# A change to a kernel

A Trainium2 kernel in raw Bass. Each change is traced through the code before it is run; then its result is given, and at the end why.

## The inputs

From the reference program:

~~~python
kernel_name = 'mk_adaln_attn_ffn_d1_seqx_r8_0d0b8c'
~~~

The reference program's inputs, by name, type and shape:

~~~text
x: float32 [64, 32, 512]
itok_B_0_15: int32 [64]
condB_codebook: float32 [64]
L0_cond_weights: float32 [16, 32, 32]
L0_attn_Wq: float32 [512, 4096]
L0_attn_bq: float32 [4096]
L0_attn_Wk: float32 [512, 4096]
L0_attn_bk: float32 [4096]
L0_attn_Wv: float32 [512, 4096]
L0_attn_bv: float32 [4096]
L0_attn_Wo: float32 [4096, 512]
L0_attn_bo: float32 [512]
L0_attn_gq: float32 [4096]
L0_attn_gk: float32 [4096]
L0_cond2_weight: float32 [512, 512]
L0_cond2_scale_log: float32 [512, 4, 1]
L0_cond2_lora_A: float32 [64, 512]
L0_cond2_lora_B: float32 [512, 64]
L0_ffn_A: float32 [8, 16, 512]
L0_ffn_B: float32 [8, 512, 16]
L0_ffn_Wr: float32 [8, 512]
L0_ffn_br: float32 [8]
~~~

## The kernel

This version passes the check below. Parts that the changes do not touch are left out, as marked.

~~~python
from contextlib import ExitStack
import concourse.bass as bass
from concourse import mybir
F32 = mybir.dt.float32
F32R = mybir.dt.float32r
I32 = mybir.dt.int32
ALU = mybir.AluOpType
ACT = mybir.ActivationFunctionType
AX = mybir.AxisListType.X
P = 128
B, C, D = 64, 32, 512
KI = D // P
TOK = B * C
HALF = TOK // 2
NT = TOK // P
NB = P // C
NCH = 4
TC = NT // NCH
CH = TC * P
H = 32
DH = 128
# ... lines 22 to 27 left out
G = 4
RANK = 64
LORA_SCALE = 32.0 / RANK
NCODE = 64
E_ = 8
R_ = 16
LR = E_ * R_ + E_
# ... lines 35 to 76 left out
def build(nc, x_nat, x_tr, cond_w, cond_idx, codebook, wqk, wv_in, wo_in, vecs, bo, w2, scale_log,
          lora_a, lora_bt, awr, bmat, br, out_t):
    spill = nc.dram_tensor("score_spill", (H, P, NT * C), F32, kind="Internal").ap()
    v_spill = nc.dram_tensor("v_spill", (NP, NT, P, 2 * DH), F32, kind="Internal").ap()
    with ExitStack() as ctx:
        def sb(name, shape, dt=F32):
            return ctx.enter_context(nc.sbuf_tensor(name, shape, dt))
        def sem(name):
            return ctx.enter_context(nc.semaphore(name))
        vec = sb("vec", [P, H, 5])
# ... lines 87 to 91 left out
        cb = sb("cb", [P, NCODE])
# ... lines 93 to 96 left out
        sl = sb("sl", [P, KI * G])
# ... lines 98 to 111 left out
        with ExitStack() as mem_x:
            xs_hi = mem_x.enter_context(nc.sbuf_tensor("xs_hi", [P, 7, 2, HALF], F32R))
            xs_lo = mem_x.enter_context(nc.sbuf_tensor("xs_lo", [P, 7, 2, HALF], F32R))
        wo_main = sb("wo_main", [P, 14, 2, 1024], F32R)
        with ExitStack() as mem_v:
            wv = mem_v.enter_context(nc.sbuf_tensor("wv", [P, WV_ALL], F32R))
        with ExitStack() as mem_qk:
            wa = mem_qk.enter_context(nc.sbuf_tensor("wa", [P, 4096], F32R))
            qk = mem_qk.enter_context(nc.sbuf_tensor("qk", [P, 4096], F32))
# ... lines 121 to 124 left out
        with ExitStack() as mem_a:
            snap = mem_a.enter_context(nc.sbuf_tensor("snap", [P, 4, 512], F32))
            qreg = mem_a.enter_context(nc.sbuf_tensor("qreg", [P, 4096], F32))
            sqst = mem_a.enter_context(nc.sbuf_tensor("sqst", [P, 5, 512], F32))
# ... lines 129 to 137 left out
        mixw = qreg[:, 0:2048].rearrange("p (t n) -> p t n", t=NT)
# ... lines 139 to 142 left out
        x_in = {c: t[:, k * 2048:(k + 1) * 2048].rearrange("p (t f) -> p t f", t=TC)
                for c, t, k in ((0, qk, 0), (2, qk, 1), (1, accr, 0), (3, accr, 1))}
        b12 = (sqst[:, 0, :], snap[:, 2, :], sqst[:, 0, :], qk[:, 3584:4096])
# ... lines 146 to 155 left out
        update = (qreg[:, 1024:2048], accr[:, 2048:3072])
# ... lines 157 to 170 left out
        pt = weights_b[:, 0:2048].rearrange("p (a h t n) -> p a h t n", a=2, h=2, t=TC)
        vb_first = [t[:, k:k + 1024].rearrange("p (t n) -> p t n", t=TC) for t, k in ((qk, 0), (qk, 1024), (spare, 2048), (spare, 3072))]
        vb = [values_b[:, k:k + 2, :].rearrange("p a n -> p (a n)").rearrange("p (t n) -> p t n", t=TC) for k in (2, 0)]
# ... lines 174 to 179 left out
        lsum = small[:, 1108:1112]
        linv = small[:, 1116:1120]
        lex = small[:, 1124:1156].rearrange("p (t e) -> p t e", t=TC)
        rl = weights_b[:, 2048:2048 + TC * LR].rearrange("p (t n) -> p t n", t=TC)
        b_part = (b_part_hi[:, :], b_part_lo[:, :])
        low_t = (low_t_hi[:, :], low_t_lo[:, :])
        def last_raw(half):
            return bank[(7, 4)[half]]
        def last_lowt(half):
            return bank[(5, 0)[half]]
        def last_fin(half, i):
            return bank[((6, 7, 2, 3), (4, 5, 1, 6))[half][i]]
        def wo_slot(p):
            return wo_main[:, p] if p < 14 else wo_tail[:, p - 14]
        bank = [ctx.enter_context(nc.psum_tensor(f"bank{i}", [P, 512], F32)) for i in range(8)]
        def bank_a(s):
            return bank[4 - 4 * (s % 2)]
        def bank_b(s):
            return bank[5 - 4 * (s % 2)]
        def bank_c(s):
            return bank[6 - 4 * (s % 2)]
        def values(b):
            return vb_first[b] if b < 4 else vb[b % 2]
        def pv_bank(b, r):
            return bank[4 + 2 * (b % 2) + r]
        def pv_part(b, r, h):
            return pv_bank(b, r)[:, h * 256:(h + 1) * 256].rearrange("p (t n) -> p t n", t=TC)
        def ot_part(o, r):
            return o.rearrange("p (t r n) -> p r t n", t=TC, r=2)[:, r]
        def mix_bank(g, r):
            return bank[4 * (g == 1) + (2, 0, 1, 3)[r]]
        def mix_block(j, t0, t1):
            src = bank[0][j * C:(j + 1) * C, :].rearrange("p (n t) -> p t n", t=NT)[:, t0:t1]
            return mixw[j * C:(j + 1) * C, t0:t1, j * C:(j + 1) * C], src
        def mixed_at(g, r):
            return {0: 1, 3: 3, 1: 5, 2: 7}[r] + g if g < 2 else 4 * g + ({0: 1, 3: 2, 1: 3, 2: 4} if g == 2 else {1: 1, 0: 2, 2: 3, 3: 4})[r]
        X_ACT = ((0, 0), (1, 0), (0, 3), (1, 3), (0, 1), (1, 1), (0, 2), (1, 2),
                 (2, 0), (2, 3), (2, 1), (2, 2), (3, 1), (3, 0), (3, 2), (3, 3))
        X_DVE = ((0, "l1"), (1, "l1"), (0, "l2"), (1, "l2"), (0, "t1"), (1, "t1"), (0, "t2"), (0, "t3"), (0, "t4"), (0, "l3"),
                 (1, "t2"), (1, "t3"), (1, "t4"), (1, "l3"), (2, "l1"), (2, "l2"), (2, "t1"), (2, "t2"), (2, "t3"), (2, "l3"),
                 (2, "t4"), (3, "l1"), (3, "t1"), (3, "t2"), (3, "l2"), (3, "t3"), (3, "l3"), (3, "t4"))
        T_LO = ((0, 5), (1, 5), (0, 6), (1, 6), (0, 7), (1, 7), (0, 4), (1, 4),
                (2, 5), (2, 6), (2, 7), (3, 6), (3, 5), (3, 7), (2, 4), (3, 4))
        def x_act_at(g, r):
            return X_ACT.index((g, r)) + 1
        def x_dve_at(g, what):
            return X_DVE.index((g, what)) + 1
        def t_at(g, slot):
            return T_LO.index((g, slot)) + 1
        ld_cond = sem("ld_cond")
        ld_x = [sem(f"ld_x{c}") for c in range(NCH)]
        ld_vec = sem("ld_vec")
        ld_code = sem("ld_code")
# ... lines 233 to 247 left out
        mix_first = sem("mix_first")
        mix_done = sem("mix_done")
# ... lines 250 to 253 left out
        x_act = sem("x_act")
        x_dve = sem("x_dve")
# ... lines 256 to 326 left out
        N_SQ = 4 * N_QK
        def sq_slot(count):
            return sqst[:, (count - 1 - SQ_DIRECT) % 3, :]
        def acc_of(kind, n):
            return acc[:, kind, n * CH:(n + 1) * CH]
        block = ctx.enter_context(nc.Block())
        @block.sync
        def _(sp):
            def load_x(c):
                sp.dma_start(x_in[c], x_nat[:, c * TC:(c + 1) * TC, :]).then_inc(ld_x[c], 16)
            sp.dma_start(cw, cond_w).then_inc(ld_cond, 16)
            load_x(0)
            load_x(2)
            sp.dma_start(wraw[:, 0:1024], wqk[0]).then_inc(ld_raw, 16)
            load_x(1)
            load_x(3)
            sp.dma_start(br_sb[:, :], br).then_inc(ld_ffn, 16)
            sp.dma_start(bo_sb[:, :], bo).then_inc(ld_ffn, 16)
            def load_raw(h):
                sp.wait_ge(w_lo[1], h)
                sp.wait_ge(w_lo[4], h)
                sp.wait_ge(s_added[3], h)
                sp.wait_ge(s_added[4], h)
                sp.dma_start(wraw[:, 0:1024], wqk[h]).then_inc(ld_raw, 16)
            load_raw(1)
            sp.wait_ge(mixed, 4 * KI)
            sp.wait_ge(t_lo, 16)
            for rows in (slice(0, RANK), slice(RANK, P)):
                sp.dma_start(la[rows], lora_a).then_inc(ld_lora[0], 16)
                sp.dma_start(lbt[rows], lora_bt).then_inc(ld_lora[0], 16)
            sp.dma_start(qv[0], w2[:, 0:1024]).then_inc(ld_quant[0], 16)
# ... lines 358 to 376 left out
            for s in range(1, N_QK):
# ... lines 378 to 381 left out
                if s == N_QK - 2:
                    load_v_raw(0, 1)
                    sp.wait_ge(w_eff_done, 1)
                    for rows in (slice(0, RANK), slice(RANK, P)):
                        sp.dma_start(la[rows], lora_a).then_inc(ld_lora[1], 16)
                        sp.dma_start(lbt[rows], lora_bt).then_inc(ld_lora[1], 16)
# ... lines 388 to 394 left out
            def store_v(s, c, done):
# ... lines 396 to 398 left out
                if is_half(u):
                    t0 = 8 * (c % 10 - 1) + 2 * (u % 2)
                    dst = v_spill[pairs[0], t0:t0 + 2].rearrange("t p n -> p t n")
                else:
                    t = 8 * (c % 10 - 1) + tile_of(u)
                    dst = v_spill[pairs[0]:pairs[1] + 1:pairs[1] - pairs[0], t].rearrange("a p n -> p a n")
                sp.dma_start(dst, v_out[c].rearrange("p (t n) -> p t n", t=2)).then_inc(v_stored[c], 16)
            def load_scores(q):
# ... lines 407 to 409 left out
                sp.dma_start(sc[q % 2].rearrange("p (a n) -> p a n", a=8),
                             spill[8 * g:8 * g + 8, :, c * TC * C:(c + 1) * TC * C].rearrange("a p n -> p a n"))\
                  .then_inc(ld_sc[q % 2], 16)
            def load_v(b):
# ... lines 414 to 418 left out
                sp.dma_start(values(b), v_spill[p, c * TC:(c + 1) * TC].rearrange("t p n -> p t n"))\
# ... lines 420 to 509 left out
            for half in range(2):
                at = slice((NCH - 1) * CH + half * CH // 2, (NCH - 1) * CH + (half + 1) * CH // 2)
                if half == 0:
                    for i in (0, 2):
                        sp.wait_ge(fin_done, (NCH - 1) * KI + i + 2)
                        sp.dma_start(out_t[:, i:i + 2, at], xr[(NCH - 1) % 2][:, i:i + 2, 0:CH // 2]).then_inc(stored, 16)
                else:
                    for i in (0, 2):
                        sp.wait_ge(fin_done, NCH * KI + i + 1)
                        sp.dma_start(out_t[:, i, at], xr[(NCH - 1) % 2][:, i, CH // 2:CH]).then_inc(stored, 16)
            sp.wait_ge(stored, 16 * (NCH * KI + 2))
        @block.tensor
        def _(pe):
            def warm_up(count):
                for _ in range(count):
                    pe.matmul(bank[7][:, 0:P], rqk[:, 0:P], rqk[:, 0:P], start=True, stop=True)
            pe.wait_ge(warm_ready, 1)
            warm_up(7)
            pe.wait_ge(ld_cond, 32)
            pe.wait_ge(onehot_done, 1)
            for n in range(C // NG8):
                for j in range(NB):
                    ins = pe.matmul(bank[0][j * C:(j + 1) * C, n * P:(n + 1) * P].rearrange("p (n t) -> p n t", t=NT),
                                    cw[:, n * C:(n + 1) * C], pick[:, :, j * NT:(j + 1) * NT], start=True, stop=True)
            ins.then_inc(mix_raw, 1)
            for i in range(8):
                j = i % NB
                pe.matmul(bank[7][j * C:(j + 1) * C, 0:NT], cw[:, 0:C], pick[:, 0, 0:NT], start=True, stop=True)
            warm_up(2)
            def mix_block_of(g, r, c, i):
                for t in range(TC):
                    ins = pe.matmul(mix_bank(g, r)[:, t * P:(t + 1) * P], x_in[c][:, t, i * P:(i + 1) * P],
                                    mixw[:, c * TC + t, :], start=True, stop=True)
                ins.then_inc(mixed, 1)
            def mix_chunk(c):
                pe.wait_ge(ld_x[c], 16)
                pe.wait_ge(mix_first if c == 0 else mix_done, NB)
                for i in range(KI):
                    mix_block_of(i % 2, (0, 3)[i // 2] if c == 0 else (1, 2)[i // 2], c, i)
            def mix_group(g):
                kt = g % 2
                if g == 2:
                    pe.wait_ge(x_act, x_act_at(0, 2))
                    pe.wait_ge(x_dve, x_dve_at(0, "l3"))
                    pe.wait_ge(ld_x[1], 16)
                    mix_block_of(g, 0, 1, kt)
                    mix_block_of(g, 3, 1, kt + 2)
                    pe.wait_ge(ld_x[3], 16)
                    mix_block_of(g, 1, 3, kt)
                    mix_block_of(g, 2, 3, kt + 2)
                else:
                    pe.wait_ge(x_act, x_act_at(2, 1))
                    mix_block_of(g, 1, 3, kt)
                    pe.wait_ge(x_dve, x_dve_at(2, "t1"))
                    mix_block_of(g, 0, 1, kt)
                    pe.wait_ge(x_dve, x_dve_at(2, "l3"))
                    mix_block_of(g, 2, 3, kt + 2)
                    pe.wait_ge(x_dve, x_dve_at(2, "t4"))
                    mix_block_of(g, 3, 1, kt + 2)
            def lora(half):
                pe.wait_ge(ld_lora[half], 64)
                for k in range(2):
                    rows, ob = slice(k * RANK, (k + 1) * RANK), 2 * half + k
                    ins = pe.matmul(bank[3 + 4 * k][:, :], lbt[rows, ob * P:(ob + 1) * P], la[rows], start=True, stop=True)
                ins.then_inc(lora_done, 1)
            def product(s, j, dst, first):
                k = 0
                if s < N_QK:
                    h, n = s // 2, s % 2
                    for kt in range(2):
                        for lo, xpart in ((0, xs_hi), (0, xs_lo), (1, xs_hi)):
                            col = wa_cols(j, h) + lo * WA_LO[j] + kt * P
                            if k == 5:
                                weights_ahead(s, j)
                            ins = pe.matmul(dst[:, :], wa[:, col:col + P], xpart[:, j - 1, kt, n * CH:(n + 1) * CH],
                                            start=(first and k == 0), stop=(k == 5), skip_group_check=True)
                            k += 1
                else:
                    u = s - N_QK
                    last = 11 if is_half(u) else 5
                    for tp in range(2 if is_half(u) else 1):
                        t = 2 * (u % 2) + tp if is_half(u) else tile_of(u)
                        for kt in range(2):
                            for xpart, lo in ((xs_hi, 0), (xs_hi, 1), (xs_lo, 0)):
                                if k == last:
                                    weights_ahead(s, j)
                                if is_half(u):
                                    col = wv_at(j, lo, u // 2) + kt * 256
                                    rhs, out = wv[:, col:col + 256], dst[:, tp * 256:(tp + 1) * 256]
                                else:
                                    ma, mb = (wv_at(j, lo, part) // 256 + kt for part in range(2))
                                    rhs = wv_256[:, ma:mb + 1:mb - ma, :]
                                    out = dst[:, :].rearrange("p (a n) -> p a n", a=2)
                                ins = pe.matmul(out, xpart[:, j - 1, kt, t * P:(t + 1) * P], rhs,
                                                start=(first and k == 0), stop=(k == last), skip_group_check=True)
                                k += 1
                ins.then_inc(p_done[j], 1)
# ... lines 607 to 613 left out
                    pe.wait_ge(v_lo[j], (s - N_QK + 2) // 4 + 1)
            def first_weights(s):
                return s < 2 or N_QK <= s < N_QK + 3
            def weights(s, j):
                if first_weights(s):
                    weights_ready(s, j)
            def weights_ahead(s, j):
                s, j = {6: (s, 5), 5: (s + 1, 1), 1: (s - 1, 7), 7: (s + 1, 2), 2: (s - 1, 4), 4: (s, 3), 3: (s + 1, 6)}[j]
                if s < N_ST and not first_weights(s):
                    weights_ready(s, j)
            def p1(s):
                weights(s, 1)
                if s < 2:
                    pe.wait_ge(x_act, x_act_at(2 * s + 1, 1 - s))
                    pe.wait_ge(x_dve, x_dve_at(2 * s + 1, "l1"))
                elif s <= N_QK + 1:
                    pe.wait_ge(sq_ready, sq_k_lo(s - 2))
                else:
                    pe.wait_ge(c21_done, s - 1)
                product(s, 1, bank_a(s), True)
            def p2(s):
                weights(s, 2)
                if s < 2:
                    pe.wait_ge(x_act, x_act_at(2 * s + 1, 3))
                    pe.wait_ge(x_dve, x_dve_at(2 * s + 1, ("t1", "l2")[s]))
                if s >= 2:
                    pe.wait_ge(c11_done, s - 1)
                product(s, 2, bank_c(s), True)
            def p6(s):
                weights(s, 6)
                if s < 2:
                    pe.wait_ge(t_lo, t_at(2 * s + 1, 6))
                pe.wait_ge(a1_kept, s + 1)
                product(s, 6, bank_a(s), False)
            def p5(s):
                weights(s, 5)
                if s < 2:
                    pe.wait_ge(w_lo[6], 1)
                    pe.wait_ge(t_lo, t_at(2 * s + 1, 5))
                    pe.wait_ge(x_dve, x_dve_at(2 * s + 1, "l3"))
                if s >= 2:
                    pe.wait_ge(c12_done, s - 1)
                product(s, 5, bank_b(s), True)
            def p7(s):
                weights(s, 7)
                if s < 2:
                    pe.wait_ge(t_lo, t_at(2 * s + 1, 7))
                pe.wait_ge(a2_kept, s + 1)
                product(s, 7, bank_a(s), False)
            def p4(s):
                weights(s, 4)
                if s < 2:
                    pe.wait_ge(t_lo, t_at(2 * s + 1, 4))
                pe.wait_ge(a3_kept, s + 1)
                product(s, 4, bank_a(s), False)
            def p3(s):
                weights(s, 3)
                if s < 2:
                    pe.wait_ge(x_act, x_act_at(2 * s + 1, 2))
                    pe.wait_ge(x_dve, x_dve_at(2 * s + 1, "l3"))
                pe.wait_ge(c22_done, s + 1)
                product(s, 3, bank_b(s), False)
            def scores(h):
                dst = bank[3 + 4 * (h % 2)]
# ... lines 678 to 685 left out
                for n in range(NCH):
                    s, part = 2 * h + n % 2, ("lo", "hi")[n // 2]
                    q, k = blk["q_" + part, s % (3 if part == "lo" else 2)], blk["k_" + part, s % 2]
                    for t in range(TC):
                        for j in range(NB):
                            cols = slice(t * P + j * C, t * P + (j + 1) * C)
                            at = (n * TC + t) * C
                            ins = pe.matmul(dst[j * C:(j + 1) * C, at:at + C], q[:, cols], k[:, cols],
                                            start=True, stop=True)
                ins.then_inc(scored, 1)
            def norm_sums():
                pe.wait_ge(acc_done, N_SQ - SQ_DIRECT)
                pe.wait_ge(kept, H)
                for t in range(NT):
                    for j in range(NB):
                        cols = slice(t * P + j * C, t * P + (j + 1) * C)
                        pe.matmul(bank[3][j * C:(j + 1) * C, t:t + 1], acc[:, 0, cols], ones[:, 0:1], start=True, stop=True)
                for j in range(NB):
                    keys = acc[:, 1, :].rearrange("p (t n) -> p t n", t=NT)[:, :, j * C:(j + 1) * C]
                    ins = pe.matmul(bank[7][j * C:(j + 1) * C, :].rearrange("p (t k) -> p t k", t=NT), ones[:, 0:C], keys,
                                    start=True, stop=True)
                ins.then_inc(stat_done, 1)
# ... lines 708 to 735 left out
            def pv(b):
# ... lines 737 to 755 left out
                for h in range(2):
                    for t in range(TC):
                        for d in range(2):
                            for r in range(2):
                                rows = slice(r * 64, (r + 1) * 64)
                                out = pv_bank(b, r)[d * 64:(d + 1) * 64, (h * TC + t) * 64:(h * TC + t + 1) * 64]
                                ins = pe.matmul(out, values(b)[rows, t, h * DH + d * 64:h * DH + (d + 1) * 64],
                                                pt[rows, b % 2, h, t, r * 64:(r + 1) * 64], start=True, stop=True)
                ins.then_inc(pv_done, 1)
# ... lines 765 to 786 left out
            def project_out(b, outputs=range(KI)):
# ... lines 788 to 791 left out
                for i in outputs:
# ... lines 793 to 797 left out
                    for h in range(2):
                        col = h * D + i * P
                        for wpart, opart in ((0, 0), (0, 1), (1, 0)):
                            ins = pe.matmul(bank[i][:, :], wo_slot(p)[:, wpart, col:col + P], ot[:, b % 2, opart, h, :],
                                            start=(p == 0 and k == 0), stop=(p == NP - 1 and k == 5))
                            k += 1
                    if p == NP - 1:
                        ins.then_inc(o_sum, 1)
                    elif i == outputs[-1]:
                        ins.then_inc(o_done, 1)
            def low_product(half):
                pe.wait_ge(w_eff_done, 2)
                pe.wait_ge(ld_awr, 16)
                for i in (2 * half, 2 * half + 1):
                    for ob in range(KI):
                        at = (ob % 2) * D + i * P
                        ins = pe.matmul(bank[4 + half][:, (i % 2) * LR:(i % 2 + 1) * LR], qf[ob // 2][:, at:at + P],
                                        awr_sb[:, ob, :], start=(ob == 0), stop=(ob == KI - 1))
                ins.then_inc(low_raw, 1)
            def job_bank(k):
                return bank[(4, 5, 4, 4, 5, 4, 5)[k]]
            def low_rank(c, half):
                pe.wait_ge(res_done, KI * (c + 1))
                pe.wait_ge(low_ready, 2)
                for t in (2 * half, 2 * half + 1):
                    for i in range(KI):
                        ins = pe.matmul(job_bank(half)[:, (t % 2) * LR:(t % 2 + 1) * LR],
                                        xr[c % 2][:, i, t * P:(t + 1) * P], lowmat[:, i, :],
                                        start=(i == 0), stop=(i == KI - 1))
                ins.then_inc(rl_done, 1)
            def transpose_low(c):
                pe.wait_ge(low_scaled, c + 1)
                for t in range(TC):
                    ins = pe.transpose(job_bank(2)[:, t * P:(t + 1) * P], rl[:, t, 0:E_ * R_], ident[:, :])
                ins.then_inc(lowt_raw, 1)
            def expert(c, i):
                for bp, lp in ((0, 0), (1, 0), (0, 1)):
# ... lines 835 to 839 left out
                    ins = pe.matmul(job_bank(3 + i)[:, :], b_part[bp][:, i * P:(i + 1) * P], low_t[lp],
                                    start=((bp, lp) == (0, 0)), stop=(lp == 1))
                ins.then_inc(fin_raw, 1)
            def last_router(half):
                c = NCH - 1
                for i in range(KI):
                    if half == 0:
                        pe.wait_ge(res_done, KI * c + i + 1)
                    for t in range(2):
                        ins = pe.matmul(last_raw(half)[:, t * LR:(t + 1) * LR],
                                        xr[c % 2][:, i, (2 * half + t) * P:(2 * half + t + 1) * P], lowmat[:, i, :],
                                        start=(i == 0 and t == 0), stop=(i == KI - 1), skip_group_check=True)
                ins.then_inc(rl_done, 1)
            def last_transpose(half):
                pe.wait_ge(low_scaled, NCH + half)
                for t in range(2):
                    ins = pe.transpose(last_lowt(half)[:, t * P:(t + 1) * P], rl[:, 2 * half + t, 0:E_ * R_], ident[:, :])
                ins.then_inc(lowt_raw, 1)
            def last_expert(half, i, parts):
                cols = slice(half * CH // 2, (half + 1) * CH // 2)
                for bp, lp in parts:
# ... lines 861 to 866 left out
                    ins = pe.matmul(last_fin(half, i)[:, 0:CH // 2], b_part[bp][:, i * P:(i + 1) * P], low_t[lp][:, cols],
                                    start=((bp, lp) == (0, 0)), stop=(lp == 1), skip_group_check=True)
                if parts[-1] == (0, 1):
                    ins.then_inc(fin_raw, 1)
# ... lines 871 to 890 left out
            def hold(count):
                for _ in range(count):
                    pe.matmul(bank[1][:, :], wo_slot(NP - 1)[:, 0, 0:P], ot[:, 1, 0, 0, :], start=True, stop=True)
# ... lines 894 to 896 left out
            last_router(1)
            hold(1)
            for half in range(2):
                last_transpose(half)
                hold(2)
                for i in range(2):
                    last_expert(half, i, ((0, 0), (1, 0)))
                for i in range(2):
                    last_expert(half, i, ((0, 1),))
                for i in range(2, KI):
                    last_expert(half, i, ((0, 0), (1, 0), (0, 1)))
        @block.scalar
        def _(act):
            act.dma_start(idx_i[:, :], cond_idx).then_inc(ld_cond, 16)
            act.dma_start(cb[:, :], codebook).then_inc(ld_code, 16)
            act.dma_start(sl[:, :], scale_log).then_inc(ld_code, 16)
            act.dma_start(vec[:, :, :], vecs).then_inc(ld_vec, 16)
            act.wait_ge(const_done, 1)
            act.activation(qn[:, 0:1], ones[:, 0:1], ACT.Copy)
            def split_qk(g, h):
                col, n, src = {1: (0, 512, 0), 6: (1024, 512, 1024), 7: (2048, 256, 1536), 3: (2560, 256, 1792),
                               4: (3072 + 512 * (h % 2), 256, 768)}[g]
                if g in (1, 4):
                    act.wait_ge(ld_raw, 16 * (h + 1))
                else:
                    act.wait_ge(s_added[{6: 2, 7: 3, 3: 4}[g]], h + 1)
                if g == 4:
                    if h >= 2:
                        act.wait_ge(p_done[4], 2 * h - 2)
                elif h >= 1:
                    act.wait_ge(p_done[{1: 2, 6: 5, 7: 7, 3: 3}[g]], 2 * h)
                act.activation(wa[:, col:col + n], wraw[:, src:src + n], ACT.Copy).then_inc(w_hi[g], 1)
            def split_v(j, q):
# ... lines 930 to 955 left out
                    act.wait_ge(scored, H)
                act.activation(wv_part(j, 0, q), v_raw[j], ACT.Copy).then_inc(v_hi[j], 1)
            act.wait_ge(mix_zero, 1)
            act.wait_ge(mix_raw, 1)
            for t0, t1, ready in ((0, TC, mix_first), (TC, NT, mix_done)):
                for j in (2, 3):
                    dst, src = mix_block(j, t0, t1)
                    act.activation(dst, src, ACT.Copy).then_inc(ready, 1)
            def x_block(g, r):
                kt, cols = g % 2, slice(g // 2 * CH, (g // 2 + 1) * CH)
                act.wait_ge(mixed, mixed_at(g, r))
                if r == 1 and g == 2:
                    act.wait_ge(x_dve, x_dve_at(0, "t3"))
                dst = b12[g] if r == 1 else xs_hi[:, {0: 0, 2: 2, 3: 1}[r], kt, cols]
                act.activation(dst, mix_bank(g, r)[:, :], ACT.Copy).then_inc(x_act, 1)
            def difference(g, slot):
                kt, cols = g % 2, slice(g // 2 * CH, (g // 2 + 1) * CH)
                j = {5: 1, 6: 2, 7: 3, 4: 4}[slot]
                act.wait_ge(x_dve, x_dve_at(g, f"t{j}"))
                act.activation(xs_hi[:, slot - 1, kt, cols], tt_of[g][j], ACT.Copy).then_inc(t_hi, 1)
            def keep_a1(s):
                act.wait_ge(p_done[1], s + 1)
                if s >= 1:
                    act.wait_ge(c11_done, s)
                if s < N_QK:
                    act.activation(a1, bank_a(s)[:, :], ACT.Identity, bias=vec[:, s // 2, 0:1], scale=1.0).then_inc(a1_kept, 1)
                else:
                    act.activation(a1, bank_a(s)[:, :], ACT.Copy).then_inc(a1_kept, 1)
            def keep_a2(s):
# ... lines 985 to 987 left out
                if s < N_QK:
                    act.activation(a2[s % 2], bank_a(s)[:, :], ACT.Identity, bias=vec[:, s // 2, 0:1], scale=1.0).then_inc(a2_kept, 1)
                else:
                    act.activation(a2[s % 2], bank_a(s)[:, :], ACT.Copy).then_inc(a2_kept, 1)
            def keep_a3(s):
# ... lines 993 to 995 left out
                if s < N_QK:
                    act.activation(a3, bank_a(s)[:, :], ACT.Identity, bias=vec[:, s // 2, 1:2], scale=1.0).then_inc(a3_kept, 1)
                else:
                    act.activation(a3, bank_a(s)[:, :], ACT.Copy).then_inc(a3_kept, 1)
            def square(count, kind, n, src, bias):
                if count <= SQ_DIRECT:
                    dst = acc_of(kind, n)
                else:
                    if count > SQ_DIRECT + 3:
                        act.wait_ge(acc_done, count - SQ_DIRECT - 3)
                    dst = sq_slot(count)
                if bias is None:
                    act.activation(dst, src, ACT.Square).then_inc(sq_ready, 1)
                else:
                    act.activation(dst, src, ACT.Square, bias=bias, scale=1.0).then_inc(sq_ready, 1)
            def gain(name, s, ready):
                q = blk[name, s % (3 if name == "q_lo" else 2)]
                act.activation(q, q, ACT.Copy, scale=vec[:, s // 2, 3:4]).then_inc(ready, 1)
# ... lines 1014 to 1029 left out
            act.wait_ge(ld_vec, 16)
# ... lines 1031 to 1055 left out
            for s in range(N_QK):
# ... lines 1057 to 1091 left out
                act.activation(blk["k_lo", s % 2], bank_a(s)[:, :], ACT.Identity, bias=vec[:, h, 1:2], scale=1.0)\
                   .then_inc(c21_done, 1)
                square(sq_k_lo(s), 1, s % 2, bank_a(s)[:, :], vec[:, h, 1:2])
# ... lines 1095 to 1105 left out
            def split_o(p):
# ... lines 1107 to 1116 left out
                act.activation(wo_slot(p)[:, 0, :], wo_raw[p], ACT.Copy).then_inc(wo_hi, 1)
            def out_hi(b, r):
# ... lines 1119 to 1124 left out
                for h in range(2):
                    ins = act.activation(ot_part(ot[:, b % 2, 0, h, :], r), pv_part(b, r, h), ACT.Identity,
                                         bias=vec[:, 2 * (b % NP) + h, 2:3], scale=1.0)
                ins.then_inc(o_hi, 1)
            def zero_pt(part):
# ... lines 1130 to 1134 left out
                act.activation(weights_b[:, part * 1024:(part + 1) * 1024], ones[:, 0:1].broadcast_to([P, 1024]), ACT.Copy, scale=0.0)\
# ... lines 1136 to 1139 left out
            for s in range(N_QK, N_ST):
# ... lines 1141 to 1175 left out
                act.activation(v_out[21], bank_a(s)[:, :], ACT.Copy).then_inc(c21_done, 1)
# ... lines 1177 to 1189 left out
            def low_keep(half):
                act.wait_ge(low_raw, half + 1)
                act.activation(lowmat[:, 2 * half:2 * half + 2, :], bank[4 + half][:, 0:2 * LR].rearrange("p (i n) -> p i n", i=2),
                               ACT.Copy).then_inc(low_ready, 1)
# ... lines 1194 to 1196 left out
            def keep_lowt(c):
# ... lines 1198 to 1200 left out
                act.activation(low_t[0], bank[4][:, :], ACT.Copy).then_inc(lowt_done, 1)
# ... lines 1202 to 1204 left out
            for b in range(2, STEPS, 2):
# ... lines 1206 to 1215 left out
                if b == 20:
                    act.wait_ge(ld_ffn, 48)
                    act.activation(b_part[0], b_sb, ACT.Copy).then_inc(b_hi, 1)
# ... lines 1219 to 1226 left out
            def last_keep(half):
                act.wait_ge(logit_kept, half + 1)
                src = last_raw(half)[:, 0:2 * LR].rearrange("p (t n) -> p t n", t=2)
                act.activation(rl[:, 2 * half:2 * half + 2, 0:E_ * R_], src[:, :, 0:E_ * R_], ACT.Copy).then_inc(rl_kept, 1)
# ... lines 1231 to 1234 left out
            def last_lowt_hi(half):
# ... lines 1236 to 1238 left out
                act.activation(low_t[0][:, half * CH // 2:(half + 1) * CH // 2], last_lowt(half)[:, 0:CH // 2], ACT.Copy)\
# ... lines 1240 to 1246 left out
            for i in (1, 3):
                at = slice((NCH - 1) * CH + CH // 2, NCH * CH)
                act.wait_ge(fin_done, NCH * KI + i + 1)
                act.dma_start(out_t[:, i, at], xr[(NCH - 1) % 2][:, i, CH // 2:CH]).then_inc(stored, 16)
        @block.gpsimd
        def _(pool):
# ... lines 1253 to 1255 left out
            pool.memset(mixw, 0.0).then_inc(mix_zero, 1)
# ... lines 1257 to 1260 left out
            def add_qk(k, h):
# ... lines 1262 to 1268 left out
                if k == 2:
                    pool.wait_ge(s_added[1], h + 1)
                    pool.tensor_tensor(s2, s1, a11, ALU.subtract).then_inc(s_added[2], 1)
                if k == 3:
                    if h >= 1:
                        pool.wait_ge(w_lo[7], h)
                    pool.tensor_tensor(s3, a11, a21, ALU.subtract).then_inc(s_added[3], 1)
                if k == 4:
# ... lines 1277 to 1279 left out
                    pool.tensor_tensor(s4, a12, s2, ALU.subtract).then_inc(s_added[4], 1)
            def add_v(q, parts=(1, 2)):
                a11, a12, a21, a22 = (wraw[:, i * 512:(i + 1) * 512] for i in range(4))
                s2, s1, s3, s4 = v_raw[6], v_raw[5], v_raw[7], v_raw[3]
                if 1 in parts:
# ... lines 1285 to 1293 left out
                    pool.tensor_tensor(s2, s1, a11, ALU.subtract).then_inc(sv_added[2], 1)
                if 2 in parts:
                    pool.tensor_tensor(s3, a11, a21, ALU.subtract).then_inc(sv_added[3], 1)
                    pool.wait_ge(sv_added[2], q + 1)
                    pool.tensor_tensor(s4, a12, s2, ALU.subtract).then_inc(sv_added[4], 1)
            for k in (1, 2, 3, 4):
                add_qk(k, 0)
            def t_low(g, slot):
                kt, cols = g % 2, slice(g // 2 * CH, (g // 2 + 1) * CH)
                pool.wait_ge(t_hi, t_at(g, slot))
                pool.tensor_tensor(xs_lo[:, slot - 1, kt, cols], tt_of[g][{5: 1, 6: 2, 7: 3, 4: 4}[slot]],
                                   xs_hi[:, slot - 1, kt, cols].bitcast(F32), ALU.subtract).then_inc(t_lo, 1)
# ... lines 1306 to 1313 left out
            for g, slot in T_LO:
                t_low(g, slot)
# ... lines 1316 to 1335 left out
            def low_v(j, q):
# ... lines 1337 to 1341 left out
                pool.tensor_tensor(wv_part(j, 1, q), v_raw[j], wv_part(j, 0, q).bitcast(F32), ALU.subtract).then_inc(v_lo[j], 1)
            def scale_scores(q):
# ... lines 1344 to 1346 left out
                keys = rqk[:, c * TC * C:(c + 1) * TC * C].unsqueeze(1).broadcast_to([P, 8, TC * C])
# ... lines 1348 to 1360 left out
            def low_o(p):
                pool.wait_ge(wo_hi, p + 1)
                pool.tensor_tensor(wo_slot(p)[:, 1, :], wo_raw[p], wo_slot(p)[:, 0, :].bitcast(F32), ALU.subtract)\
# ... lines 1364 to 1368 left out
            for b in range(2, STEPS, 2):
# ... lines 1370 to 1377 left out
                if b == 20:
                    pool.wait_ge(b_hi, 1)
                    pool.tensor_tensor(b_part[1], b_sb, b_part[0].bitcast(F32), ALU.subtract).then_inc(b_lo, 1)
        @block.vector
        def _(dve):
            chained = [0]
            def link(ins):
                chained[0] += 1
                ins.then_inc(chain, 1)
# ... lines 1387 to 1394 left out
            def low_qk(g, h):
# ... lines 1396 to 1398 left out
                dve.tensor_tensor(wa[:, col + n:col + 2 * n], wraw[:, src:src + n], wa[:, col:col + n].bitcast(F32),
                                  ALU.subtract).then_inc(w_lo[g], 1)
            def low_v(j, q):
# ... lines 1402 to 1406 left out
                dve.tensor_tensor(wv_part(j, 1, q), v_raw[j], wv_part(j, 0, q).bitcast(F32), ALU.subtract).then_inc(v_lo[j], 1)
            def code_steps():
                dve.wait_ge(ld_code, 32)
                link(dve.tensor_reduce(cbmax[:, 0:1], cb[:, :], AX, ALU.max, apply_absolute_value=True))
                link(dve.tensor_scalar(cbmax[:, 0:1], cbmax[:, 0:1], 1e-8, None, ALU.max))
                link(dve.reciprocal(cbmax[:, 1:2], cbmax[:, 0:1]))
                link(dve.tensor_scalar(cb[:, :], cb[:, :], cbmax[:, 1:2], None, ALU.mult))
                link(dve.tensor_tensor(step[:, 0:NCODE - 1], cb[:, 1:NCODE], cb[:, 0:NCODE - 1], ALU.subtract))
                link(dve.tensor_tensor(thr_t[:, 0:NCODE - 1], cb[:, 1:NCODE], cb[:, 0:NCODE - 1], ALU.add))
# ... lines 1416 to 1424 left out
            def code_scales(part):
# ... lines 1426 to 1434 left out
                link(dve.tensor_scalar(sl[:, :], sl[:, :], 88.0, -87.0, ALU.min, ALU.max))
                link(dve.tensor_scalar(ek[:, :], sl[:, :], LOG2E, MAGIC, ALU.mult, ALU.add))
                link(dve.tensor_scalar(ek[:, :], ek[:, :], MAGIC, None, ALU.subtract))
                link(dve.scalar_tensor_tensor(out=er[:, :], in0=ek[:, :], scalar=-LN2_HI, in1=sl[:, :], op0=ALU.mult, op1=ALU.add))
                link(dve.scalar_tensor_tensor(out=er[:, :], in0=ek[:, :], scalar=-LN2_LO, in1=er[:, :], op0=ALU.mult, op1=ALU.add))
                link(dve.tensor_scalar(ep[:, :], er[:, :], TAYLOR[0], None, ALU.mult))
                for coef in TAYLOR[1:4]:
                    link(dve.scalar_tensor_tensor(out=ep[:, :], in0=ep[:, :], scalar=coef, in1=er[:, :], op0=ALU.add, op1=ALU.mult))
            dve.wait_ge(mix_raw, 1)
            dve.wait_ge(mix_zero, 1)
            for t0, t1, ready in ((0, TC, mix_first), (TC, NT, mix_done)):
                for j in (0, 1):
                    dst, src = mix_block(j, t0, t1)
                    dve.tensor_copy(dst, src).then_inc(ready, 1)
            def x_low(g, r):
                kt, cols = g % 2, slice(g // 2 * CH, (g // 2 + 1) * CH)
                slot = {0: 0, 2: 2, 3: 1}[r]
                dve.wait_ge(x_act, x_act_at(g, r))
                dve.tensor_tensor(xs_lo[:, slot, kt, cols], mix_bank(g, r)[:, :], xs_hi[:, slot, kt, cols].bitcast(F32),
                                  ALU.subtract).then_inc(x_dve, 1)
            def difference(g, j):
                t = tt_of[g]
                if g == 3 or (g == 2 and j != 4):
                    dve.wait_ge(t_lo, t_at(g - 2, {1: 5, 2: 6, 3: 7, 4: 4}[j]))
                if j == 1:
                    dve.wait_ge(x_act, x_act_at(g, 1))
                    a, b = b12[g], mix_bank(g, 0)[:, :]
                elif j == 3:
                    dve.wait_ge(x_act, x_act_at(g, 2))
                    a, b = mix_bank(g, 2)[:, :], b12[g]
                elif j == 2:
                    dve.wait_ge(x_act, x_act_at(g, 2))
                    dve.wait_ge(x_dve, x_dve_at(g, "t1"))
                    a, b = mix_bank(g, 2)[:, :], t[1]
                else:
                    dve.wait_ge(x_dve, x_dve_at(g, "t2"))
                    a, b = mix_bank(g, 3)[:, :], t[2]
                dve.tensor_tensor(t[j], a, b, ALU.subtract).then_inc(x_dve, 1)
            def keep_update(ob):
                half, at = ob // 2, slice((ob % 2) * D, (ob % 2 + 1) * D)
                dve.wait_ge(lora_done, half + 1)
                dve.tensor_scalar(update[half][:, at], bank[7 if ob % 2 else 3][:, :], LORA_SCALE, None, ALU.mult)\
                   .then_inc(lora_used, 1)
            def normalised(ob):
                half, at = ob // 2, slice((ob % 2) * D, (ob % 2 + 1) * D)
                rows, kept = qv[half][:, at], update[half][:, at]
                dve.wait_ge(lora_used, ob + 1)
                link(dve.tensor_tensor(rows, rows, kept, ALU.add))
                v = rows.rearrange("p (g n) -> p g n", g=G)
                link(dve.tensor_tensor(v, v, grec[:, ob * G:(ob + 1) * G].unsqueeze(2).broadcast_to([P, G, P]), ALU.mult))
            def first_level(half):
                link(dve.tensor_scalar(qf[half], qv[half], 0.0, cb[:, 0:1], ALU.mult, ALU.add))
# ... lines 1487 to 1489 left out
            def straight_through(half, steps=(0, 1)):
                for step in steps:
                    link(dve.tensor_tensor(qf[half], qf[half], qv[half], (ALU.subtract, ALU.add)[step]))
# ... lines 1493 to 1497 left out
            def keep_scores(h):
# ... lines 1499 to 1503 left out
                dve.tensor_copy(stage, bank[3 + 4 * (h % 2)][:, :]).then_inc(kept, 1)
            def block_11(s):
                dve.wait_ge(p_done[2], s + 1)
                dve.wait_ge(a1_kept, s + 1)
                if s < N_QK:
                    dst = blk["q_lo", s % 3]
                    if s == 2:
                        dve.wait_ge(t_lo, t_at(2, 7))
                else:
                    dst = v_out[11]
# ... lines 1514 to 1517 left out
                dve.tensor_tensor(dst, bank_c(s)[:, :], a1, ALU.add).then_inc(c11_done, 1)
            def block_22(s):
                dve.wait_ge(p_done[5], s + 1)
                dve.wait_ge(a3_kept, s + 1)
                if s < N_QK:
                    dst = blk["k_hi", s % 2]
                    if s % 2 == 0:
                        dve.wait_ge(scored, s // 2)
                else:
                    dst = v_out[22]
                    if s > N_QK:
                        dve.wait_ge(v_stored[22], 16 * (s - N_QK))
                dve.tensor_tensor(dst, bank_b(s)[:, :], a3, ALU.add).then_inc(c22_done, 1)
            def block_12(s):
                dve.wait_ge(p_done[3], s + 1)
                dve.wait_ge(a2_kept, s + 1)
                if s < N_QK:
                    dst = blk["q_hi", s % 2]
                else:
                    dst = v_out[12]
# ... lines 1538 to 1541 left out
                dve.tensor_tensor(dst, bank_b(s)[:, :], a2[s % 2], ALU.add).then_inc(c12_done, 1)
# ... lines 1543 to 1566 left out
            dve.wait_ge(ld_vec, 16)
            dve.tensor_tensor(vec[:, :, 3], vec[:, :, 3], vec[:, :, 4], ALU.mult).then_inc(vec_ready, 1)
# ... lines 1569 to 1657 left out
            def variances():
                dve.wait_ge(stat_done, 1)
                dve.tensor_scalar(qv1n[:, :], bank[3][:, 0:NT], 1.0 / INNER, EPS, ALU.mult, ALU.add).then_inc(var_ready, 1)
                dve.tensor_scalar(kv, bank[7][:, :], 1.0 / INNER, EPS, ALU.mult, ALU.add).then_inc(var_ready, 1)
# ... lines 1662 to 1671 left out
            def shift(q):
# ... lines 1673 to 1675 left out
                dve.tensor_tensor(v, v, mx[:, :].unsqueeze(2).broadcast_to([P, C, C]), ALU.subtract).then_inc(sm_shift, 1)
# ... lines 1677 to 1683 left out
            def transpose_p(b):
# ... lines 1685 to 1690 left out
                for j in range(NB):
                    rows = slice(j * C, (j + 1) * C)
                    src = sc[q % 2][rows, (b % 4) * 256:(b % 4 + 1) * 256].rearrange("p (h t k) -> p h t k", h=2, t=TC)
                    ins = dve.transpose(pt[rows, b % 2, :, :, j * C:(j + 1) * C], src)
                ins.then_inc(pt_ready, 1)
            def out_lo(b, r):
                dve.wait_ge(o_hi, 2 * b + r + 1)
                for h in range(2):
                    ins = dve.scalar_tensor_tensor(out=ot_part(ot[:, b % 2, 1, h, :], r), in0=pv_part(b, r, h),
                                                   scalar=vec[:, 2 * (b % NP) + h, 2:3],
                                                   in1=ot_part(ot[:, b % 2, 0, h, :].bitcast(F32), r),
                                                   op0=ALU.add, op1=ALU.subtract)
                ins.then_inc(o_lo, 1)
# ... lines 1704 to 1750 left out
            def residual(c, outputs=range(KI)):
# ... lines 1752 to 1754 left out
                for i in outputs:
                    dve.wait_ge(o_sum, KI * c + i + 1)
                    a = xr[c % 2][:, i, :]
                    dve.scalar_tensor_tensor(out=a, in0=bank[i][:, :], scalar=bo_sb[:, i:i + 1], in1=a,
                                             op0=ALU.add, op1=ALU.add).then_inc(res_done, 1)
            def keep_low(c, half):
                dve.wait_ge(rl_done, 2 * c + half + 1)
                dve.tensor_copy(rl[:, 2 * half:2 * half + 2, :],
                                bank[4 + half][:, 0:2 * LR].rearrange("p (t n) -> p t n", t=2)).then_inc(rl_kept, 1)
            def logits(c):
                dve.wait_ge(rl_kept, 2 * c + 2)
                logit = rl[:, :, E_ * R_:LR]
                link(dve.tensor_tensor(lex, logit, br_sb[:, :].unsqueeze(1).broadcast_to([P, TC, E_]), ALU.add))
                link(dve.tensor_reduce(lmx, lex, AX, ALU.max))
                dve.tensor_tensor(lex, lex, lmx.unsqueeze(2).broadcast_to([P, TC, E_]), ALU.subtract).then_inc(logit_shift, 1)
            def expert_scores(c):
# ... lines 1771 to 1773 left out
                link(dve.scalar_tensor_tensor(out=lex, in0=lex, scalar=OUT_SCALE,
                                              in1=linv.unsqueeze(2).broadcast_to([P, TC, E_]),
                                              op0=ALU.mult, op1=ALU.mult))
                low = rl[:, :, 0:E_ * R_].rearrange("p t (e r) -> p t e r", e=E_)
                dve.tensor_tensor(low, low, lex.unsqueeze(3).broadcast_to([P, TC, E_, R_]), ALU.mult).then_inc(low_scaled, 1)
            def keep_lowt_lo(c):
                dve.wait_ge(lowt_done, c + 1)
                dve.tensor_tensor(low_t[1], bank[4][:, :], low_t[0].bitcast(F32), ALU.subtract)\
                   .then_inc(lowt_lo, 1)
            def add_expert(c, i):
                dve.wait_ge(fin_raw, KI * c + i + 1)
                a = xr[c % 2][:, i, :]
                dve.tensor_tensor(a, bank[4 + i % 2][:, :], a, ALU.add).then_inc(fin_done, 1)
# ... lines 1787 to 1825 left out
            def last_logits(half):
# ... lines 1827 to 1833 left out
                dve.tensor_tensor(part, part, most.unsqueeze(2).broadcast_to([P, 2, E_]), ALU.subtract).then_inc(logit_shift, 1)
# ... lines 1835 to 1844 left out
            def last_lowt_lo(half):
                cols = slice(half * CH // 2, (half + 1) * CH // 2)
                dve.wait_ge(lowt_done, NCH + half)
                dve.tensor_tensor(low_t[1][:, cols], last_lowt(half)[:, 0:CH // 2], low_t[0][:, cols].bitcast(F32), ALU.subtract)\
# ... lines 1849 to 1865 left out
def kernel(**inputs):
# ... lines 1867 to 1871 left out
    cols = lambda v: v.reshape(-1, P).T
# ... lines 1873 to 1876 left out
    laid = {
# ... lines 1878 to 1881 left out
        "codebook": np.broadcast_to(a["condB_codebook"], (P, NCODE)),
# ... lines 1883 to 1885 left out
        "vecs": np.stack([cols(a[f"L0_attn_{n}"]) for n in ("bq", "bk", "bv", "gq", "gk")], axis=2),
        "bo": cols(a["L0_attn_bo"]),
        "w2": slices(a["L0_cond2_weight"]).reshape(P, -1),
        "scale_log": slices(a["L0_cond2_scale_log"].reshape(D, G)).reshape(P, -1),
# ... lines 1890 to 1906 left out
~~~

## The check

Each version is built for the chip and then run in the instruction-level simulator with its race detector on. The run must end, and the outputs must be finite and agree with the reference within bounds. A version can fail by a data race, a semaphore race, a deadlock, NaN or inf, wrong values, a read of memory that it has not written, or a refusal by the build. The simulator fills memory that was never written with NaN and refuses most reads of bytes that still belong to an earlier tile.

## Change 1, to the kernel above

~~~diff
--- before.py
+++ after.py
@@ -191,7 +191,8 @@
             return bank[((6, 7, 2, 3), (4, 5, 1, 6))[half][i]]
         def wo_slot(p):
             return wo_main[:, p] if p < 14 else wo_tail[:, p - 14]
-        bank = [ctx.enter_context(nc.psum_tensor(f"bank{i}", [P, 512], F32)) for i in range(8)]
+        banks = ctx.enter_context(nc.psum_tensor("bank", [P, 8, 512], F32))
+        bank = [banks[:, i, :] for i in range(8)]
         def bank_a(s):
             return bank[4 - 4 * (s % 2)]
         def bank_b(s):
@@ -206,8 +207,14 @@
             return pv_bank(b, r)[:, h * 256:(h + 1) * 256].rearrange("p (t n) -> p t n", t=TC)
         def ot_part(o, r):
             return o.rearrange("p (t r n) -> p r t n", t=TC, r=2)[:, r]
-        def mix_bank(g, r):
-            return bank[4 * (g == 1) + (2, 0, 1, 3)[r]]
+        def mix_place(g, r):
+            first, at = ((0, 0), (0, 256), (1, 0), (1, 256))[r]
+            return 4 * (g == 1) + first, at
+        def mix_out(g, r):
+            first, at = mix_place(g, r)
+            return banks[:, first:first + 3:2, at:at + 256].rearrange("p r (t n) -> p r t n", t=TC)
+        def by_half(v):
+            return v.rearrange("p (t r n) -> p r t n", t=TC, r=2)
         def mix_block(j, t0, t1):
             src = bank[0][j * C:(j + 1) * C, :].rearrange("p (n t) -> p t n", t=NT)[:, t0:t1]
             return mixw[j * C:(j + 1) * C, t0:t1, j * C:(j + 1) * C], src
@@ -537,9 +544,14 @@
                 pe.matmul(bank[7][j * C:(j + 1) * C, 0:NT], cw[:, 0:C], pick[:, 0, 0:NT], start=True, stop=True)
             warm_up(2)
             def mix_block_of(g, r, c, i):
+                first, at = mix_place(g, r)
                 for t in range(TC):
-                    ins = pe.matmul(mix_bank(g, r)[:, t * P:(t + 1) * P], x_in[c][:, t, i * P:(i + 1) * P],
-                                    mixw[:, c * TC + t, :], start=True, stop=True)
+                    for d in range(2):
+                        for half in range(2):
+                            rows = slice(half * 64, (half + 1) * 64)
+                            ins = pe.matmul(bank[first + 2 * half][d * 64:(d + 1) * 64, at + t * 64:at + (t + 1) * 64],
+                                            x_in[c][rows, t, i * P + d * 64:i * P + (d + 1) * 64],
+                                            mixw[rows, c * TC + t, rows], start=True, stop=True)
                 ins.then_inc(mixed, 1)
             def mix_chunk(c):
                 pe.wait_ge(ld_x[c], 16)
@@ -625,7 +637,7 @@
                 weights(s, 1)
                 if s < 2:
                     pe.wait_ge(x_act, x_act_at(2 * s + 1, 1 - s))
-                    pe.wait_ge(x_dve, x_dve_at(2 * s + 1, "l1"))
+                    pe.wait_ge(x_dve, x_dve_at(2 * s + 1, "t1"))
                 elif s <= N_QK + 1:
                     pe.wait_ge(sq_ready, sq_k_lo(s - 2))
                 else:
@@ -650,7 +662,7 @@
                 if s < 2:
                     pe.wait_ge(w_lo[6], 1)
                     pe.wait_ge(t_lo, t_at(2 * s + 1, 5))
-                    pe.wait_ge(x_dve, x_dve_at(2 * s + 1, "l3"))
+                    pe.wait_ge(x_dve, x_dve_at(2 * s + 1, ("l3", "t4")[s]))
                 if s >= 2:
                     pe.wait_ge(c12_done, s - 1)
                 product(s, 5, bank_b(s), True)
@@ -967,7 +979,7 @@
                 if r == 1 and g == 2:
                     act.wait_ge(x_dve, x_dve_at(0, "t3"))
                 dst = b12[g] if r == 1 else xs_hi[:, {0: 0, 2: 2, 3: 1}[r], kt, cols]
-                act.activation(dst, mix_bank(g, r)[:, :], ACT.Copy).then_inc(x_act, 1)
+                act.activation(by_half(dst), mix_out(g, r), ACT.Copy).then_inc(x_act, 1)
             def difference(g, slot):
                 kt, cols = g % 2, slice(g // 2 * CH, (g // 2 + 1) * CH)
                 j = {5: 1, 6: 2, 7: 3, 4: 4}[slot]
@@ -1450,7 +1462,7 @@
                 kt, cols = g % 2, slice(g // 2 * CH, (g // 2 + 1) * CH)
                 slot = {0: 0, 2: 2, 3: 1}[r]
                 dve.wait_ge(x_act, x_act_at(g, r))
-                dve.tensor_tensor(xs_lo[:, slot, kt, cols], mix_bank(g, r)[:, :], xs_hi[:, slot, kt, cols].bitcast(F32),
+                dve.tensor_tensor(by_half(xs_lo[:, slot, kt, cols]), mix_out(g, r), by_half(xs_hi[:, slot, kt, cols].bitcast(F32)),
                                   ALU.subtract).then_inc(x_dve, 1)
             def difference(g, j):
                 t = tt_of[g]
@@ -1458,18 +1470,18 @@
                     dve.wait_ge(t_lo, t_at(g - 2, {1: 5, 2: 6, 3: 7, 4: 4}[j]))
                 if j == 1:
                     dve.wait_ge(x_act, x_act_at(g, 1))
-                    a, b = b12[g], mix_bank(g, 0)[:, :]
+                    a, b = by_half(b12[g]), mix_out(g, 0)
                 elif j == 3:
                     dve.wait_ge(x_act, x_act_at(g, 2))
-                    a, b = mix_bank(g, 2)[:, :], b12[g]
+                    a, b = mix_out(g, 2), by_half(b12[g])
                 elif j == 2:
                     dve.wait_ge(x_act, x_act_at(g, 2))
                     dve.wait_ge(x_dve, x_dve_at(g, "t1"))
-                    a, b = mix_bank(g, 2)[:, :], t[1]
+                    a, b = mix_out(g, 2), by_half(t[1])
                 else:
                     dve.wait_ge(x_dve, x_dve_at(g, "t2"))
-                    a, b = mix_bank(g, 3)[:, :], t[2]
-                dve.tensor_tensor(t[j], a, b, ALU.subtract).then_inc(x_dve, 1)
+                    a, b = mix_out(g, 3), by_half(t[2])
+                dve.tensor_tensor(by_half(t[j]), a, b, ALU.subtract).then_inc(x_dve, 1)
             def keep_update(ob):
                 half, at = ob // 2, slice((ob % 2) * D, (ob % 2 + 1) * D)
                 dve.wait_ge(lora_done, half + 1)
~~~

### Trace

**Step 1. The diff, hunk by hunk.**
- PSUM: eight `bank{i}` tensors become one `banks` [P, 8, 512] F32; `bank[i]` becomes the view `banks[:, i, :]`.
- `mix_bank` goes. `mix_place(g, r)` gives a first bank and column 0 or 256; `mix_out` is a view over two banks, `first` and `first + 2`; `by_half` splits 512 columns as (t r n).
- `mix_block_of`: one K=128 matmul per t becomes four with K=64, M=64, N=64. `mixed` still rises once per block.
- `p1`: the `x_dve` wait moves from "l1" to "t1".
- `p5`: for s=1 the `x_dve` wait moves from "l3" to "t4".
- `x_block` (ACT), `x_low` and `difference` (DVE): bank reads become `mix_out`, with SBUF sides through `by_half`.

**Step 2. PSUM allocation.** The tensor takes 8 × 512 × 4 = 16384 bytes per partition, exactly PSUM's 16 KiB, as eight 2 KiB tensors did. Each `bank[i]` is one 2 KiB bank, and uses such as `bank[7][:, 0:P]` and `bank_a(s)[:, :]` slice that view. The space is the same as before.

**Step 3. Is the split arithmetic right?** `mix_block` writes `mixw[j*C:(j+1)*C, t0:t1, j*C:(j+1)*C]`, four diagonal 32-blocks over a tile that `pool.memset(mixw, 0.0)` zeroes. Output columns 0..63 of a tile therefore need rows 0..63 only, and columns 64..127 need rows 64..127. The first trip t=0, d=0, half=0 writes bank `first`, partitions 0..63, columns `at`..`at+63`. The last, t=3, d=1, half=1, writes bank `first+2`, partitions 64..127, columns `at+192`..`at+255`. `mix_out` reads (r, t, n) at `r*2` banks, and `by_half` places it at t*128 + r*64 + n. The layouts agree.

**Step 4. Are the tiled matmuls legal?** Both operands start at partition 0 or 64, and outputs start at 0 or 64. Every output lies in one bank. Consecutive row halves go to different banks, `first` and `first+2`, so the two row tiles of one block never share a bank. Across blocks, half 0 always lands in {0,1,4,5} and half 1 in {2,3,6,7}, which preserves that separation. Every matmul is `start=True, stop=True`, so clearing has_written bits in a shared bank harms no open sum.

**Step 5. The new engine operands.** `mix_out` is [128, 2, 4, 64] with partitions in dim 0 alone. Each DVE `tensor_tensor` still has one PSUM input; the other comes from `xs_hi`, `b12` or `t[...]` in SBUF. Element types are 4-byte. Nothing here gives a refusal.

**Step 6. Where do blocks now live?** For g ≠ 1, r=0 has banks 0 and 2, columns 0..255; r=1 has banks 0 and 2, columns 256..511; r=2 and r=3 have banks 1 and 3. For g=1 add 4. Before, `(2, 0, 1, 3)[r]` put r=0 in bank 2 and r=1 in bank 0. So bank 0 is now written by the very first block, (0, 0).

**Step 7. What else is in bank 0 then?** The one-hot products write `bank[0][..., n*P:(n+1)*P]` and signal `mix_raw`. Each element (n, t) sits at column n*16 + t, since NT=16 and C=32. `mix_block(j, t0, t1)` reads them out in two phases:
- `(0, TC, mix_first)`: t = 0..3;
- `(TC, NT, mix_done)`: t = 4..15.

ACT does j=2,3 and DVE does j=0,1 in each phase, giving 2+2 = 4 = NB increments to each semaphore. The phase-two reads touch columns n*16+4 .. n*16+15 for n=0..31, that is columns 4..511 in strides.

**Step 8. Does anything hold (0, 0) back until phase two is read?** `mix_chunk(0)` runs `pe.wait_ge(ld_x[c], 16)` and `pe.wait_ge(mix_first if c == 0 else mix_done, NB)`. With c=0 the second wait is on `mix_first` >= 4, which says only that t=0..3 was copied. Then i=0 gives `mix_block_of(0, 0, 0, 0)`, writing `bank[0][0:64, 0:64]` first and through column 255 by t=3. At `mix_first` = 4, `mix_done` can be 0: ACT and DVE are still to read t=4..15. For n=0 those reads are columns 4..15, exactly bytes the first matmul overwrites. Nothing in `mix_chunk` orders them; `ld_x[0]` is a DMA completion unrelated to these copies. The old code wrote bank 2 here and reached bank 0 only for r=1, under `mix_done`. The call site of `mix_chunk` is left out, but the separate `mix_first` wait in its body is what gates chunk 0. This is an unordered write against reads of the same PSUM bytes, also a same-bank, same-quadrant access by two engines.

**Step 9. Is a second pair unordered as well?** In chunk 0 the order is (0,0), (1,0), (0,3), (1,3), and the next chunk writes (0,1) into banks 0 and 2, columns 256..511. Its waits are `ld_x[c]` and `mix_done`. ACT reads (0,0) from banks 0 and 2 after `mixed` >= 1, and DVE's l1 reads it after `x_act` >= 1; no PE wait on `x_act` or `x_dve` stands in `mix_chunk`. The Trainium skill's PSUM page says two engines in one bank and quadrant collide even at disjoint columns, reads against a PE write included. Thus (0,0)'s readers against (0,1)'s writes are also open, and (0,3) against (0,2) in banks 1 and 3 likewise.

**Step 10. Groups 2 and 3.** `mix_group(2)` waits `x_act` >= 7 and `x_dve` >= 10; position 10 is (0,"l3"), past l1, l2 and t1..t4 of g=0, so all old readers are done. Inside the group, (2,1) writes banks 0 and 2 behind `ld_x[3]` only, while ACT may read (2,0). `mix_group(3)` begins (3,1) after `x_act` >= 11, with DVE's t1 of g=2 still possibly reading (2,0) in the same banks. These are further collisions of the same sort.

**Step 11. The edited product waits.** `p1(0)` writes bank 4 after `x_act` >= 6 and `x_dve` >= 6 (t1 of g=1); the readers l1, t1 and the r=1 copy are all covered. `p1(1)` in bank 0 waits `x_act` >= 14, past (3,1) at 13, and (3,"t1"), position 23. `p2` in bank 6 or 2 has the same reader set, covered once `p1` has issued. `p5(1)` in bank 1 waits (3,"t4"), position 28, the last DVE reader; `p5(0)` in bank 5 waits (1,"l3"), position 14, after t2..t4. These waits raise no cycle: each target increment depends on mix blocks issued earlier.

**Step 12. Weighing.** Layout, legality and the product waits hold. The fault met first is in `mix_chunk(0)`: (0,0) now overwrites bank 0 after `mix_first` alone, while the `mix_done` copies still have to read it. Damaged mixing weights would also follow on some timings, but the missing order exists on every run and precedes any output comparison. The forecast is a reported data race on bank 0, with the shared-bank pairs of steps 9 and 10 behind it.

Verdict before the run: it fails with a data race (chance of passing: 4 in 100).

### Result

The version failed with a data race.

~~~text
PsumBankConflict: PSUM bank conflict (core 0): PE WRITE(bank) and the earlier DVE READ(bank) both use PSUM bank 0, partitions 0-31, and nothing orders them: the earlier instruction is DVE instruction #6 and engine PE is only synchronized with DVE instructions through #5.
Prior Instruction I-17257 : DVE TensorCopy out=[dt.float32@qreg_set+512:[[4096, 32], [128, 12], [1, 32]]] in=[dt.float32@bank_set+4:[[4096, 32], [1, 12], [16, 32]]]  update:S[mix_done]++1
Current Instruction I-905 :  PE Matmult wait:S[mix_first]>=4 out=[dt.float32@bank_set:[[4096, 64], [1, 64]]] in=[dt.float32@qreg_set:[[4096, 64], [1, 64]], dt.float32@qk_set:[[4096, 64], [1, 64]]] start_tensor_calc=True stop_tensor_calc=True tile_size=(64, 64) tile_position=(0, 0) 
~~~

## Trying a fix

Step 8 found this: I-905, released by `mix_first` >= 4, writes bank 0 while I-17257, DVE #6, still reads it before its `mix_done` increment. Waiting on `mix_done` cures it; the shared pairs of steps 9 and 10 also need PE waits on their readers.

~~~diff
--- before.py
+++ after.py
@@ -556,6 +556,8 @@
             def mix_chunk(c):
                 pe.wait_ge(ld_x[c], 16)
-                pe.wait_ge(mix_first if c == 0 else mix_done, NB)
+                pe.wait_ge(mix_done, NB)
                 for i in range(KI):
+                    if c != 0:
+                        pe.wait_ge(x_dve, x_dve_at(i % 2, ("l1", "l2")[i // 2]))
                     mix_block_of(i % 2, (0, 3)[i // 2] if c == 0 else (1, 2)[i // 2], c, i)
             def mix_group(g):
@@ -568,14 +570,17 @@
                     mix_block_of(g, 3, 1, kt + 2)
                     pe.wait_ge(ld_x[3], 16)
+                    pe.wait_ge(x_dve, x_dve_at(2, "l1"))
                     mix_block_of(g, 1, 3, kt)
+                    pe.wait_ge(x_dve, x_dve_at(2, "l2"))
                     mix_block_of(g, 2, 3, kt + 2)
                 else:
                     pe.wait_ge(x_act, x_act_at(2, 1))
+                    pe.wait_ge(x_dve, x_dve_at(2, "t1"))
                     mix_block_of(g, 1, 3, kt)
-                    pe.wait_ge(x_dve, x_dve_at(2, "t1"))
+                    pe.wait_ge(x_act, x_act_at(3, 1))
                     mix_block_of(g, 0, 1, kt)
-                    pe.wait_ge(x_dve, x_dve_at(2, "l3"))
+                    pe.wait_ge(x_dve, x_dve_at(2, "t4"))
                     mix_block_of(g, 2, 3, kt + 2)
-                    pe.wait_ge(x_dve, x_dve_at(2, "t4"))
+                    pe.wait_ge(x_dve, x_dve_at(3, "t2"))
                     mix_block_of(g, 3, 1, kt + 2)
             def lora(half):
~~~

Every raw read of bank 0 now precedes (0, 0). The second block of each bank pair waits for the first block's earlier readers, and group 3 waits for group 2's last readers. No awaited count needs a block that PE issues after the wait. The new risk is a deadlock, if left-out DVE or ACT lines between those counted instructions wait for a later product. The printed orders make that unlikely, so a pass is likelier than not. Chance of passing: 80 in 100.

The patched version passed the check.

The pass confirms that the patched waits leave no conflict that the check finds, and that the deadlock feared over left-out lines did not arise. It cures the fault and keeps the 64-row tiling. It gives up chunk 0's overlap with the `mix_done` copies; no printed line now waits on `mix_first`. The waits for the shared pairs were not tested alone, and the patched version was not run on a chip.

## Why change 1 failed

The Trainium skill's PSUM page decides the case: two engines' accesses to one bank and quadrant must be ordered. Before the change `(2, 0, 1, 3)[r]` kept block (0, 0) in bank 2, and bank 0 was first reached by r=1, behind `mix_done`. A chip can be harmed too: that page gives `PSUM_COLLISION` and wrong read data, and an early matmul would also destroy mixing weights not yet copied.

The trace in hindsight. The cause was reached in step 8, on the groundwork of steps 6 and 7. Its "exactly bytes the first matmul overwrites" holds for DVE's reads in partitions 0..63 only; ACT's, in partitions 64..127, are hit by the block's d=1 matmuls. The positions in steps 10 and 11 (7, 10, 11, 6, 14, 23, 28) recount correctly from `X_ACT` and `X_DVE`. "These waits raise no cycle" in step 11 rested on issue order in left-out lines; the patched version keeps those waits and its run ended.

The shared-bank pairs of steps 9 and 10 were never reported, since the first check stopped earlier and the patched version orders them. The list in those steps is short of the pairs in group 1, of (2, 3) with (2, 2), of t4's read of (2, 3) with the write of (3, 2), which waited only for (2, "l3"), and of group 3's own (3, 1) with (3, 0) and (3, 2) with (3, 3). The patch covers these as well.

To carry over. When a change moves matmul outputs to other PSUM banks, list every earlier access by another engine to each newly used bank, in the quadrants written, and check that the writer's waits cover them all, directly or through a chain, not only the phase that makes its operands ready. When two blocks come to share a bank, check the readers of one against the writer and the readers of the other, where they are on different engines and in the same quadrant, even at disjoint columns.
